# A change to a kernel

A Trainium2 kernel in raw Bass. Each change is traced through the code before it is run; then its result is given, and at the end why.

## The inputs

From the reference program:

~~~python
kernel_name = 'mk_xattn_seq_d2_seqx_r4_06a0a1'
~~~

The reference program's inputs, by name, type and shape:

~~~text
x: float32 [8, 100, 512]
ctx_2048: float32 [8, 361, 512]
mask_BxS2_bf1: bool [8, 361]
L0_xattn_ln1_scale: float32 [512]
L0_xattn_ln1_offset: float32 [512]
L0_xattn_wq1: float32 [512, 2048]
L0_xattn_bq1: float32 [2048]
L0_xattn_wk1: float32 [512, 2048]
L0_xattn_bk1: float32 [2048]
L0_xattn_wv1: float32 [512, 2048]
L0_xattn_bv1: float32 [2048]
L0_xattn_wo1: float32 [2048, 512]
L0_xattn_bo1: float32 [512]
L0_xattn_bias_k1: float32 [1, 1, 16, 128]
L0_xattn_bias_v1: float32 [1, 1, 16, 128]
L0_xattn_ln2_scale: float32 [512]
L0_xattn_ln2_offset: float32 [512]
L0_xattn_wq2: float32 [512, 2048]
L0_xattn_bq2: float32 [2048]
L0_xattn_wk2: float32 [512, 2048]
L0_xattn_bk2: float32 [2048]
L0_xattn_wv2: float32 [512, 2048]
L0_xattn_bv2: float32 [2048]
L0_xattn_wo2: float32 [2048, 512]
L0_xattn_bo2: float32 [512]
L0_xattn_bias_k2: float32 [1, 1, 16, 128]
L0_xattn_bias_v2: float32 [1, 1, 16, 128]
L0_xattn_ln_mlp_scale: float32 [512]
L0_xattn_ln_mlp_offset: float32 [512]
L0_xattn_w_fc1: float32 [512, 2048]
L0_xattn_b_fc1: float32 [2048]
L0_xattn_w_fc2: float32 [2048, 512]
L0_xattn_b_fc2: float32 [512]
L1_xattn_ln1_w: float32 [512]
L1_xattn_ln1_b: float32 [512]
L1_xattn_q_w: float32 [512, 512]
L1_xattn_q_b: float32 [512]
L1_xattn_k_w: float32 [512, 512]
L1_xattn_k_b: float32 [512]
L1_xattn_v_w: float32 [512, 512]
L1_xattn_v_b: float32 [512]
L1_xattn_cproj_w: float32 [512, 512]
L1_xattn_cproj_b: float32 [512]
L1_xattn_ln2_w: float32 [512]
L1_xattn_ln2_b: float32 [512]
L1_xattn_fc_w: float32 [512, 2048]
L1_xattn_fc_b: float32 [2048]
L1_xattn_proj_w: float32 [2048, 512]
L1_xattn_proj_b: float32 [512]
~~~

## The kernel

This version passes the check below. Parts that the changes do not touch are left out, as marked.

~~~python
from contextlib import ExitStack
import concourse.bass as bass
from concourse import mybir
ALU = mybir.AluOpType
ACT = mybir.ActivationFunctionType
F32 = mybir.dt.float32
F32R = mybir.dt.float32r
U8 = mybir.dt.uint8
P = 128
BATCH, LQ, LK, D = 8, 100, 361, 512
NB = BATCH // 2
ROWS = NB * LQ
LT = LK + 1
DC = D // P
TC = 3
# ... lines 16 to 18 left out
HG = 4
HD1 = 32
FF = 16
# ... lines 22 to 25 left out
GN = 16
# ... lines 27 to 30 left out
STAGE = 3
MS = 4
NF = 2 * FF
NS = 2 * 16
# ... lines 35 to 54 left out
def tails(n):
# ... lines 56 to 64 left out
        elif u in (5, 6):
# ... lines 66 to 74 left out
    if 0 < G < GN and u == 0:
        items.append(("q", G, 3))
    if G + 1 < GN and u >= 13:
# ... lines 78 to 87 left out
T_ATT1 = 304
def job_list():
# ... lines 90 to 95 left out
    for G in range(GN):
        for h in range(HG):
            if G + 1 < GN:
                add(16 * G + 11 + h // 2, "q", G + 1, h)
                add(16 * G + 13 + h, "k", G + 1, h)
            if G + 1 < GN:
# ... lines 102 to 104 left out
    for h in range(HG):
        add(257 + h, "v", GN - 1, h)
    add(260, "a", 1)
    add(260, "b", 0)
    for h in range(HG):
        add(261 + max(0, h - 1), "o", GN - 1, h)
# ... lines 111 to 117 left out
    for j in range(4):
        add(T_MLP[0] + NF - 1 + j // 2, "1q", j)
        add(T_ATT1 + 14, "1c", 0, j)
        add(T_ATT1 + 30, "1c", 1, j)
    F = NF
    for t in (("a", F), ("a", F + 1), ("b", F), ("a", F + 2)):
        add(T_ATT1 + 20, *t)
# ... lines 125 to 128 left out
    return [(due, key) for due, _, key in sorted(jobs)]
JOBS = job_list()
JOB = {key: j for j, (_, key) in enumerate(JOBS)}
IN_W1 = {("a", 1): 0, ("b", 0): 1, ("a", 2): 2, **{("1c", 1, j): j for j in range(4)}}
IN_M = [key for _, key in JOBS if key not in IN_W1 and key[0] != "k"]
M_AT = {key: i for i, key in enumerate(IN_M)}
def jobs_due(step):
    return sum(due <= step for due, _ in JOBS)
def sum_step(un):
    G, k = divmod(un, 16)
# ... lines 139 to 148 left out
for i_ in range(2, 4 * GN):
# ... lines 150 to 153 left out
MASK_DUE = [296, 297] + [T_ATT1 + 4 * (b - 1) + 1 for b in range(2, BATCH)]
def build(nc, T, out):
    col = column_table()
    norms = [("L0_xattn_ln1_scale", "L0_xattn_ln1_offset"), ("L0_xattn_ln2_scale", "L0_xattn_ln2_offset"),
             ("L0_xattn_ln_mlp_scale", "L0_xattn_ln_mlp_offset"), ("L1_xattn_ln1_w", "L1_xattn_ln1_b"),
# ... lines 159 to 164 stand in the diff
        def sb(name, shape, dt, at=None, skip=0):
            size = 4 if dt != U8 else 1
            for s in shape[1:]:
                size *= s
            if at is None:
                where = place["next"]
                place["next"] += (size + 31) // 32 * 32
            else:
                where = at + skip
            place[name] = where
            assert where + size <= 229344, (name, where + size)
            return nc.alloc_sbuf_tensor_at(name, shape, dt, offset=where)
        U = sb("U", [P, 2, DC * HG * ROWS], F32R)
        pT = sb("pT", [P, 2, 2, TC * ROWS], F32R)
        qT = sb("qT", [P, 2, HG * ROWS], F32R)
# ... lines 180 to 183 left out
        stage = sb("stage", [P, STAGE, D], F32)
        ctxT = sb("ctxT", [P, 2, 2, TRA], F32R)
        kT = sb("kT", [P, 2, 2, LT], F32R)
# ... lines 187 to 189 left out
        tmp = sb("tmp", [P, 2, ROWS], F32)
# ... lines 191 to 199 left out
        ctxT_raw = sb("ctxT_raw", [P, 2, 2, TRA], F32, place["ctxT"])
        ctxN_raw = sb("ctxN_raw", [P, DC, 2, PW], F32, place["ctxN"])
        hT1 = sb("hT1", [P, 2, DC * ROWS], F32R, place["qT"])
        HT = [hT0, hT1]
        ln_q = [sb("ln_q0", [P, DC, ROWS], F32, place["hT"]), sb("ln_q1", [P, DC, ROWS], F32, place["qT"])]
        ln_c = [sb("ln_c0", [P, DC, ROWS], F32, place["hT"], 4 * DC * ROWS),
                sb("ln_c1", [P, DC, ROWS], F32, place["qT"], 4 * DC * ROWS)]
        part = [sb("part0", [P, 2, 2, ROWS], F32R, place["pT"]),
                sb("part1", [P, 2, 2, ROWS], F32R, place["U"], 25600)]
        gtmp = [sb("gtmp0", [P, 2, ROWS], F32, place["pT"], 16 * ROWS),
                sb("gtmp1", [P, 2, ROWS], F32, place["U"], 25600 + 16 * ROWS)]
        kring_raw = sb("kring_raw", [P, HG, 2, D], F32, place["kring"])
        w1 = sb("w1", [P, 4, 2, D], F32R, place["ctxN"])
        w1_raw = sb("w1_raw", [P, 4, 2, D], F32, place["ctxN"])
        mask_u8 = sb("mask_u8", [P, 2, 364], U8, place["ctxN"], 16384)
        q3 = sb("q3", [3 * HD1, 2, HG, 4 * LQ], F32R, place["U"])
        k3 = sb("k3", [3 * HD1, 2, HG, LT], F32R, place["U"], 12800)
        v1 = sb("v1", [P, 2, 2, TC * D], F32R, place["U"], 25600)
# ... lines 218 to 224 stand in the diff
        V_BANK = [5, 6, 7, 5]
        O_LAST = [5, 6, 7, 4]
        ACC = [2, 3, 4, 7]
        K1_BANK, X1_BANK, A1_BANK = 0, 1, 6
# ... lines 229 to 231 left out
        def sem(name):
            return ctx.enter_context(nc.semaphore(name))
        S.cols_in = sem("cols_in")
        S.ident_cleared = sem("ident_cleared")
        S.ident_ready = sem("ident_ready")
        S.mean_ready = sem("mean_ready")
        S.prob_cleared = sem("prob_cleared")
        S.extra_a = sem("extra_a")
        S.extra_ready = sem("extra_ready")
        S.eps_ready = sem("eps_ready")
        S.w_hi = sem("w_hi")
        S.w_ready = sem("w_ready")
        S.q_mm = sem("q_mm")
        S.k_mm = sem("k_mm")
        S.s_mm = sem("s_mm")
        S.t_mm = sem("t_mm")
        S.u_mm = sem("u_mm")
        S.v_mm = sem("v_mm")
        S.o_mm = sem("o_mm")
        S.q_hi = sem("q_hi")
        S.q_lo = sem("q_lo")
        S.k_hi = sem("k_hi")
        S.k_lo = sem("k_lo")
        S.k_col = sem("k_col")
        S.nm_ready = sem("nm_ready")
        S.exp_ready = sem("exp_ready")
        S.rden_ready = sem("rden_ready")
        S.p_ready = sem("p_ready")
        S.pt_hi = sem("pt_hi")
        S.pt_lo = sem("pt_lo")
        S.p0_copied = sem("p0_copied")
        S.u_hi = sem("u_hi")
        S.u_lo = sem("u_lo")
        S.v_tmp = sem("v_tmp")
        S.v_hi = sem("v_hi")
        S.v_lo = sem("v_lo")
        S.x_add = sem("x_add")
        S.ln_sum = sem("ln_sum")
        S.ln_mean = sem("ln_mean")
        S.ln_cent = sem("ln_cent")
        S.ln_sq = sem("ln_sq")
        S.ln_ss = sem("ln_ss")
        S.ln_var = sem("ln_var")
        S.ln_std = sem("ln_std")
        S.ln_rstd = sem("ln_rstd")
        S.ln_cs = sem("ln_cs")
        S.ln_y = sem("ln_y")
        S.ln_hi = sem("ln_hi")
        S.ln_lo = sem("ln_lo")
        S.up_mm = sem("up_mm")
        S.dn_mm = sem("dn_mm")
        S.m_mm = sem("m_mm")
        S.m_gelu = sem("m_gelu")
        S.m_hi = sem("m_hi")
        S.m_lo = sem("m_lo")
        S.m_add = sem("m_add")
        S.q1_mm = sem("q1_mm")
        S.q1_hi = sem("q1_hi")
        S.q1_lo = sem("q1_lo")
        S.p1_cleared = sem("p1_cleared")
        S.mask_a = sem("mask_a")
        S.mask_ready = sem("mask_ready")
        S.k1_mm = sem("k1_mm")
        S.k1_hi = sem("k1_hi")
        S.k1_lo = sem("k1_lo")
        S.v1_mm = sem("v1_mm")
        S.v1_hi = sem("v1_hi")
        S.v1_lo = sem("v1_lo")
        S.s1_mm = sem("s1_mm")
        S.nm1_ready = sem("nm1_ready")
        S.exp1_ready = sem("exp1_ready")
        S.rden1_ready = sem("rden1_ready")
        S.p1_ready = sem("p1_ready")
        S.p1_act = sem("p1_act")
        S.t1_mm = sem("t1_mm")
        S.pt1_hi = sem("pt1_hi")
        S.pt1_lo = sem("pt1_lo")
# ... lines 309 to 315 stand in the diff
        S.k1w_lo = sem("k1w_lo")
        S.v1w_in = sem("v1w_in")
        S.v1w_hi = sem("v1w_hi")
        S.v1w_lo = sem("v1w_lo")
        S.c_mm = sem("c_mm")
        S.c_add = sem("c_add")
        S.cT_hi = sem("cT_hi")
        S.cT_lo = sem("cT_lo")
        S.cN_hi = sem("cN_hi")
        S.cN_lo = sem("cN_lo")
        S.x_in = [sem(f"x_in{k}") for k in range(2)]
        S.w_in = [sem(f"w_in{k}") for k in range(STAGE)]
        S.ctxT_in = [sem(f"ctxT_in{k}") for k in range(2)]
        S.ctxN_in = [sem(f"ctxN_in{k}") for k in range(DC)]
        S.p0_in = [sem(f"p0_in{b}") for b in range(NB)]
        S.mask_in = [sem(f"mask_in{k}") for k in range(2)]
        S.qs_out = [sem(f"qs_out{k}") for k in range(2)]
        S.qm_in = [sem(f"qm_in{k}") for k in range(2)]
        S.out_saved = [sem(f"out_saved{k}") for k in range(2)]
        def f32(ap):
            return ap.bitcast(F32)
# ... lines 337 to 346 left out
        def released(key):
            kind = key[0]
            if kind == "q":
                return S.q_mm, HG * key[1] + key[2] + 1
            if kind == "v":
                return S.v_mm, HG * key[1] + key[2] + 1
            if kind == "o":
                return S.o_mm, DC * key[1] + DC
            if kind == "a":
                return S.up_mm, key[1] + 1
            if kind == "b":
                return S.dn_mm, key[1] + 1
            if kind == "1q":
                return S.q1_mm, 4 + key[1] + 1
            return S.c_mm, DC
        def source_of(key):
            kind = key[0]
            if kind in "qkvo":
                return T["w" + kind][stage_of(key[1])[1], HG * (key[1] % HG) + key[2]]
            if kind in "ab":
                return T["f" + kind][key[1] // NF, key[1] % FF]
            return T[kind][key[-1]]
        def hT_c(hT, p_, c):
            return hT[:, p_, c * ROWS:(c + 1) * ROWS]
        def x_c(half, c):
            return xT[:, half, c * ROWS:(c + 1) * ROWS]
# ... lines 373 to 380 left out
        def p_rows(t, h):
            return t.rearrange("p (t n) -> p t n", t=TC)[:, :, h * LQ:(h + 1) * LQ]
        def turned(bank_):
            return bank_[:, 0:TC * LQ].rearrange("p (t n) -> p t n", t=TC)
# ... lines 385 to 388 left out
        def col_c(name, c):
            return cols[:, col[name] + c:col[name] + c + 1]
        def ctxT_c(i, c, t0=0, t1=LT):
            return [ctxT[:, i % 2, p_, c * LT + t0:c * LT + t1] for p_ in range(2)]
# ... lines 393 to 398 left out
        def x_complete(li):
# ... lines 400 to 405 left out
            return S.c_add, DC * (li - 7)
# ... lines 407 to 415 left out
            return 0, 64 + 32 * (Q - 4)
        def o_bank(G, c):
# ... lines 418 to 427 stand in the diff
        def q1_bank(Q):
            return bank[Q % 2 if Q < 4 else X1_BANK][:, 0:ROWS]
# ... lines 430 to 436 stand in the diff
        block = ctx.enter_context(nc.Block())
        @block.sync
        def _(sp):
            loaded = [0]
            def load_jobs(upto):
                for j in range(loaded[0], min(upto, len(JOBS))):
                    if j >= STAGE:
                        sp.wait_ge(S.w_ready, j - STAGE + 1)
                    sp.dma_start(stage[:, j % STAGE, :], source_of(JOBS[j][1])).then_inc(S.w_in[j % STAGE], 16)
                    loaded[0] = j + 1
            def load_ctxT(i):
                if i >= 2:
                    before = i - 2
                    if before < 4 * GN:
                        sp.wait_ge(S.k_mm, HG * before + HG)
                    else:
                        sp.wait_ge(S.k1_mm, 4 * (before - 4 * GN) + 4)
                        sp.wait_ge(S.v1_mm, TC * (before - 4 * GN) + TC)
                batch = stage_of(i // NB)[0] * NB + i % NB if i < 4 * GN else i - 4 * GN
                sp.dma_start(ctxT_raw[:, i % 2, 1, :], T["ctx"][batch, :, NAT:NAT + TRA]).then_inc(S.ctxT_in[i % 2], 16)
# ... lines 457 to 462 left out
            def spread_p0(r):
                G, b = divmod(r, NB)
# ... lines 465 to 469 left out
            def save_q(Q):
                half, j = divmod(Q, 4)
                sp.wait_ge(S.q1_lo, Q + 1)
                for p_ in range(2):
                    k = qs_of(Q)[0]
                    sp.dma_start(q_dram[half * NB:(half + 1) * NB, :, p_, j, :].rearrange("b p n -> p b n"),
                                 f32(qs[k][:, p_, :]).rearrange("p (b n) -> p b n", b=NB)).then_inc(S.qs_out[k], 16)
            def load_q(b):
                sp.wait_ge(S.qs_out[0], 64 if b < NB else 192)
                sp.wait_ge(S.qs_out[1], 64)
                if b < 2:
                    sp.wait_ge(S.o_mm, DC * GN)
                else:
                    sp.wait_ge(S.s1_mm, HEADS * (b - 1))
                for k, q_part, _ in PARTS3:
                    sp.dma_start(f32(q3[k * HD1:(k + 1) * HD1, b % 2]),
                                 q_dram[b, :, q_part].rearrange("(i r) j n -> r i (j n)", i=HG))\
# ... lines 487 to 500 stand in the diff
                if b >= NB:
# ... lines 502 to 509 stand in the diff
                sp.wait_ge(S.dn_mm, 1)
                for j in range(4):
# ... lines 512 to 516 left out
            def load_mask(b):
                if b < 2:
                    sp.wait_ge(S.v_tmp, HG * GN)
# ... lines 520 to 523 left out
            def save_out(half, c):
                sp.wait_ge(S.m_add, DC * (2 + half) + c + 1)
                sp.dma_start(out[half, :, c * ROWS:(c + 1) * ROWS], x_c(half, c)).then_inc(S.out_saved[half], 16)
            sp.dma_start(xT[:, 0], T["x"][0]).then_inc(S.x_in[0], 16)
            load_jobs(1)
            load_ctxT(0)
            sp.dma_start(cols[:], T["cols"]).then_inc(S.cols_in, 16)
            load_jobs(STAGE)
            load_jobs(STAGE + 2)
            load_ctxT(1)
            load_jobs(len([key for due, key in JOBS if due < 0]))
# ... lines 535 to 537 left out
            for n in range(NU + NTAIL):
                load_jobs(jobs_due(n - 1) + STAGE)
                if n % 4 == 0 and n // 4 + 1 in range(2, 4 * GN):
                    load_ctxT(n // 4 + 1)
# ... lines 542 to 544 left out
                if n % 4 == 3 and 0 <= n // 4 - 1 < 4 * GN:
                    spread_p0(n // 4 - 1)
            for F in range(NF):
                load_jobs(jobs_due(T_MLP[0] + F - 1) + STAGE)
                if F in (2, 3):
                    load_ctxT(4 * GN + F - 2)
# ... lines 551 to 556 left out
            load_jobs(jobs_due(T_MLP[0] + NF) + STAGE)
            for Q in range(4):
                save_q(Q)
# ... lines 560 to 579 stand in the diff
                if F - FF in range(DC):
                    save_out(0, F - FF)
            load_jobs(len(JOBS))
            for c in range(DC):
# ... lines 584 to 587 left out
        def _(pool):
# ... lines 589 to 592 left out
            def place_free(key):
                kind = key[0]
                if key in (("a", 1), ("b", 0), ("a", 2)):
                    pool.wait_ge(S.u_mm, NU)
                elif kind == "1c" and key[1] == 1:
                    pool.wait_ge(S.v1_mm, BATCH * TC)
                elif kind == "k":
                    if key[1] >= 1:
                        pool.wait_ge(S.k_mm, 16 * (key[1] - 1) + 12 + key[2] + 1)
                elif M_AT[key] >= MS:
                    pool.wait_ge(*released(IN_M[M_AT[key] - MS]))
            def split(j):
                key = JOBS[j][1]
                src = stage[:, j % STAGE, :]
                hi, lo = place_of(key)
                pool.wait_ge(S.w_in[j % STAGE], 16 * (j // STAGE + 1))
# ... lines 609 to 612 left out
            def convert_mask(b):
                if b < 2:
                    pool.wait_ge(S.v_lo, HG * GN)
# ... lines 616 to 618 left out
                mask = mask_off[0:LQ, b % 2, 1:LT]
# ... lines 620 to 631 left out
            def second_context(b):
                split_context(4 * GN + b)
            def norm_sum(li):
                half = norm_half(li)
# ... lines 636 to 639 left out
                nc.gpsimd.tensor_tensor(dst, x_c(half, 0), x_c(half, 1), ALU.add).then_inc(S.ln_sum, 1)
                for c in (2, 3):
                    pool.wait_ge(S.ln_sum, 3 * li + c - 4)
                    nc.gpsimd.tensor_tensor(dst, dst, x_c(half, c), ALU.add).then_inc(S.ln_sum, 1)
# ... lines 644 to 652 left out
            def norm_scale(li):
                k = norm_buffer(li)
                pool.wait_ge(S.ln_rstd, 2 * li + 2)
                for c in range(DC):
                    y = ln_c[k][:, c, :]
# ... lines 658 to 664 stand in the diff
            extra += [(s7 + 0.3, 0, norm_sum, 7), (s7 + 2.9, 0, norm_square_sum, 7), (s7 + 6.6, 0, norm_scale, 7),
                      (s8 + 0.95, 0, norm_sum, 8),
                      (s8 + 4.6, 0, norm_square_sum, 8), (s8 + 8.6, 0, norm_scale, 8)]
            extra.sort(key=lambda e: e[:2])
            done = 0
            for j in range(len(JOBS)):
                while done < len(extra) and extra[done][0] < JOBS[j][0]:
                    extra[done][2](extra[done][3])
# ... lines 673 to 675 left out
        def _(pe):
# ... lines 677 to 709 left out
            def queries(G, h):
                key = ("q", G, h)
                tile_ready(key)
                if h == 0:
# ... lines 714 to 717 left out
                    elif G == 1:
# ... lines 719 to 725 left out
            def keys(n):
# ... lines 727 to 733 left out
                for c in range(DC):
# ... lines 735 to 737 left out
                    mm = split_mms(bank[n % 2][:, 0:LT], w_cols(key, c), ctxT_c(i, c), c == 0, c == DC - 1)
                mm.then_inc(S.k_mm, 1)
            def logits(n):
# ... lines 741 to 750 left out
                split_mms(bank[2 + n % 2][0:LQ, 0:LT], [qT[:, p_, a:a + LQ] for p_ in range(2)],
                          [kT[:, n % 2, p_, :] for p_ in range(2)], True, True).then_inc(S.s_mm, 1)
# ... lines 753 to 795 left out
            def project(G, c):
                for h in range(HG):
# ... lines 798 to 806 left out
                    elif h == 0 and G < GN - 1:
                        pe.wait_ge(S.x_add, DC * G + c)
                    elif h == 0 and c == DC - 1:
# ... lines 810 to 813 left out
            def up(f):
# ... lines 815 to 818 left out
                elif f == NF:
                    pe.wait_ge(S.k1_lo, NS)
                elif f == NF + 1:
# ... lines 822 to 832 left out
            def down(f):
# ... lines 834 to 837 left out
                if f == 0:
                    pe.wait_ge(S.nm_ready, NU)
                    pe.wait_ge(S.x_add, DC * GN)
                elif f == NF:
                    pe.wait_ge(S.c_add, 2 * DC)
                    pe.wait_ge(S.pt1_lo, NU1)
                elif f % FF == 0:
# ... lines 845 to 852 left out
            def queries1(Q):
                half, j = divmod(Q, 4)
                key = ("1q", j)
                tile_ready(key)
                if j == 0:
                    norm_ready(6 + half)
                if half == 0:
# ... lines 860 to 868 left out
            def values1(b, t, chunks):
                i = 4 * GN + b
                if chunks[0] == 0:
                    if b == 0 and t == 0:
                        pe.wait_ge(S.v1w_hi, 4)
                        pe.wait_ge(S.v1w_lo, 4)
                        pe.wait_ge(S.ln_cent, DC * 7)
                    elif b == 0 and t == 2:
# ... lines 877 to 884 stand in the diff
                    mm = split_mms(v1_bank(b, t)[0:TK[t], :], ctxT_c(i, c, t * P, t * P + TK[t]),
                                   two(w1[:, c]), c == 0, c == DC - 1)
                if c == DC - 1:
                    mm.then_inc(S.v1_mm, 1)
            def keys1(s, chunks):
                b, j = divmod(s, 4)
                i = 4 * GN + b
                if chunks[0] == 0:
                    if b == 0:
                        pe.wait_ge(S.k1w_hi, j + 1)
                        pe.wait_ge(S.k1w_lo, j + 1)
                    if j == 0:
                        pe.wait_ge(S.cT_hi, 2 * i + 2)
                        pe.wait_ge(S.cT_lo, 2 * i + 2)
                    if s == 0:
                        pe.wait_ge(S.q1_lo, 3)
                    else:
                        pe.wait_ge(S.k1_lo, s)
                for c in chunks:
                    w = [kring[:, j, p_, c * P:(c + 1) * P] for p_ in range(2)]
                    mm = split_mms(bank[K1_BANK][:, 0:LT], w, ctxT_c(i, c), c == 0, c == DC - 1)
                if c == DC - 1:
                    mm.then_inc(S.k1_mm, 1)
            def logits1(u):
# ... lines 909 to 915 stand in the diff
                    pe.wait_ge(S.nm1_ready, u - 1)
                else:
                    pe.wait_ge(S.m_add, 2 * DC)
                pe.matmul(bank[2 + u % 2][0:LQ, 0:LT], q3[:, b % 2, i, j * LQ:(j + 1) * LQ], k3[:, s % 2, i, :],
                          start=True, stop=True).then_inc(S.s1_mm, 1)
            def turn1(u):
# ... lines 922 to 927 left out
                for t in range(TC):
# ... lines 929 to 931 left out
            def value_sums1(s, t):
                b, j = divmod(s, 4)
                K = TK[t]
                if t == 0:
                    pe.wait_ge(S.pt1_hi, (s + 1) * HG)
                    pe.wait_ge(S.pt1_lo, (s + 1) * HG)
                    pe.wait_ge(S.v1_hi, (b + 1) * TC)
                    pe.wait_ge(S.v1_lo, (b + 1) * TC)
                    if s >= 1:
                        pe.wait_ge(S.y_lo, s)
                mm = split_mms(bank[A1_BANK][:, 0:ROWS],
                               [v1[0:K, b % 2, p_, t * D + j * P:t * D + (j + 1) * P] for p_ in range(2)],
                               [pT[0:K, s % 2, p_, t * ROWS:(t + 1) * ROWS] for p_ in range(2)],
                               t == 0, t == TC - 1)
                if t == TC - 1:
                    mm.then_inc(S.a_mm, 1)
            def project1(half, c):
# ... lines 949 to 962 stand in the diff
                mm.then_inc(S.c_mm, 1)
            pe.wait_ge(S.mean_ready, 1)
# ... lines 965 to 970 left out
            for n in range(NU + NTAIL):
# ... lines 972 to 983 left out
                for kind, G, k in tails(n):
                    if kind == "u":
                        value_sums(G, k)
                    elif kind == "v":
                        values(G, k)
                    elif kind == "o":
# ... lines 990 to 994 left out
            def mlp_steps(m):
                for F in range(NF):
                    if 1 <= F < NF - 1 and (m == 0 or F > 1):
                        up(NF * m + F + 1)
                    elif F == NF - 1 and m == 0:
# ... lines 1000 to 1008 left out
            keys1(0, range(DC))
            values1(0, 0, range(DC))
# ... lines 1011 to 1016 stand in the diff
                    if 0 <= u - LAG < NU1:
                        turn1(u - LAG)
                    if u < NU1:
                        logits1(u)
                    if s + AHEAD < NS and KEYS1[i]:
                        keys1(s + AHEAD, KEYS1[i])
                    if s >= BEHIND and i < TC:
                        value_sums1(s - BEHIND, i)
                    if v1_tile(s) and VALUES1[i]:
                        values1(*v1_tile(s), VALUES1[i])
                    if s == S_CPROJ:
# ... lines 1028 to 1030 left out
                if s == 1:
                    pe.wait_ge(S.v1_lo, TC)
# ... lines 1033 to 1035 left out
                if s == S_CPROJ + 2:
                    pe.wait_ge(S.c_add, DC)
                    norm_mean(8)
                if s == S_CPROJ + 6:
                    norm_var(8)
                if s == NS:
# ... lines 1042 to 1048 left out
        def _(act):
            def high(dst, src, bias=0.0):
                return nc.scalar.activation(dst, src, ACT.Identity, bias=bias)
# ... lines 1052 to 1056 left out
            def norm_scale(li, chunks=range(DC)):
                k = norm_buffer(li)
                for c in chunks:
                    act.wait_ge(S.ln_sq, DC * li + c + 1)
                    nc.scalar.activation(ln_c[k][:, c, :], ln_c[k][:, c, :], ACT.Identity,
                                         scale=col_c(norm_cols(li)[0], c)).then_inc(S.ln_cs, 1)
# ... lines 1063 to 1066 left out
            def norm_high(li, chunks=range(DC)):
                k = norm_buffer(li)
                for c in chunks:
                    act.wait_ge(S.ln_y, DC * li + c + 1)
                    high(hT_c(HT[k], 0, c), ln_c[k][:, c, :], col_c(norm_cols(li)[1], c)).then_inc(S.ln_hi, 1)
            def query_high(G, h):
                act.wait_ge(S.q_mm, HG * G + h + 1)
                high(qT[:, 0, h * ROWS:(h + 1) * ROWS], bank[M_BANK][:, 0:ROWS], head_col("bq", G, h))\
                    .then_inc(S.q_hi, 1)
            def key_high(n):
                act.wait_ge(S.k_mm, n + 1)
                high(kT[:, n % 2, 0, 1:LT], bank[n % 2][:, 1:LT], head_col("bk", n // 16, n % HG))\
                    .then_inc(S.k_hi, 1)
            def turned_high(n):
                r, h = divmod(n, HG)
                act.wait_ge(S.t_mm, n + 1)
                high(p_rows(pT[:, r % 2, 0, :], h), turned(bank[T_BANK])).then_inc(S.pt_hi, 1)
                if h == 0 and r >= 2:
                    act.wait_ge(S.p0_in[(r - 2) % NB], 16 * ((r - 2) // NB + 1))
                high(p0_row[0:1, r % 2, h * LQ:(h + 1) * LQ], bank[T_BANK][0:1, 0:LQ]).then_inc(S.p0_copied, 1)
            def exponent(n):
                act.wait_ge(S.nm_ready, n + 1)
                x, k = prob[0:LQ, n % PB, 0:LT], n % PB
                nc.scalar.activation(x, x, ACT.Exp, scale=-1.0, bias=nmax[0:LQ, k:k + 1],
                                     accum_out=denom[0:LQ, k:k + 1]).then_inc(S.exp_ready, 1)
            def value_sum_high(G, k):
                b, c = divmod(k, DC)
                act.wait_ge(S.u_mm, 16 * G + k + 1)
                high(u_rows(0, b, c), bank[U_BANK[c % 2]][:, 0:ROWS].rearrange("p (h n) -> p h n", h=HG))\
                    .then_inc(S.u_hi, 1)
            def value_high(G, h):
                act.wait_ge(S.v_tmp, HG * G + h + 1)
                high(v_out(0, h), tmp[:, h % 2, :], head_col("bv", G, h)).then_inc(S.v_hi, 1)
            def gelu_high(f):
                bias, _, gelu = mlp[f // NF]
# ... lines 1102 to 1104 left out
                elif f == NF:
                    act.wait_ge(S.a_mm, NS - 4)
# ... lines 1107 to 1110 left out
                nc.scalar.activation(g, bank[f % 2][:, 0:ROWS], gelu, bias=col_c(bias, f % FF))\
                    .then_inc(S.m_gelu, 1)
                act.wait_ge(S.m_gelu, f + 1)
                high(part[f // NF][:, f % 2, 0, :], g).then_inc(S.m_hi, 1)
            def query1_high(Q):
                half, j = divmod(Q, 4)
# ... lines 1117 to 1122 left out
                high(qs[k][:, 0, :], q1_bank(Q), col_c("L1_xattn_q_b", j))\
                    .then_inc(S.q1_hi, 1)
            def values1_high(b, t):
                act.wait_ge(S.v1_mm, b * TC + t + 1)
                high(v1[0:TK[t], b % 2, 0, t * D:(t + 1) * D], v1_bank(b, t)[0:TK[t], :]).then_inc(S.v1_hi, 1)
# ... lines 1128 to 1134 stand in the diff
                act.wait_ge(S.t1_mm, u + 1)
                high(p_rows(pT[:, s % 2, 0, :], i), turned(bank[T1_BANK[u % 2]])).then_inc(S.pt1_hi, 1)
            def exponent1(u):
                act.wait_ge(S.nm1_ready, u + 1)
                x, k = prob1[0:LQ, u % PB, 1:LT], u % PB
                nc.scalar.activation(x, x, ACT.Exp, scale=-1.0, bias=nmax[0:LQ, k:k + 1],
                                     accum_out=denom[0:LQ, k:k + 1]).then_inc(S.exp1_ready, 1)
            def normalise1(u):
                act.wait_ge(S.rden1_ready, u + 1)
                x, k = prob1[0:LQ, u % PB, 1:LT], u % PB
# ... lines 1145 to 1155 stand in the diff
            def key_weight_high(j):
                act.wait_ge(S.k1w_in, 64)
                high(kring[:, j, 0, :], kring_raw[:, j, 1, :]).then_inc(S.k1w_hi, 1)
            def context_high(i, halves=(0, 1)):
                act.wait_ge(S.ctxT_in[i % 2], 16 * (i // 2 + 1))
                for k in halves:
                    a = slice(k * HALF_T, (k + 1) * HALF_T)
                    high(ctxT[:, i % 2, 0, a], ctxT_raw[:, i % 2, 1, a]).then_inc(S.cT_hi, 1)
            def natural_high(un):
                c = un % DC
                act.wait_ge(S.ctxN_in[c], 16 * (un // DC + 1))
                high(ctxN[:, c, 0, :], ctxN_raw[:, c, 1, :]).then_inc(S.cN_hi, 1)
# ... lines 1168 to 1174 left out
            for n in range(NU + NTAIL):
# ... lines 1176 to 1192 left out
                for kind, G, k in tails(n):
                    if kind == "u":
                        value_sum_high(G, k)
                    elif kind == "v":
                        value_high(G, k)
                    elif kind == "q":
# ... lines 1199 to 1210 left out
            def mlp_steps(m):
                for F in range(NF):
                    if 1 <= F < NF - 1:
                        gelu_high(NF * m + F + 1)
                    elif F and m == 0:
# ... lines 1216 to 1220 left out
                    if m == 0 and F in (10, 11):
                        context_high(4 * GN + F - 10)
# ... lines 1223 to 1230 left out
                query1_high(Q)
            key1_high(0)
            values1_high(0, 0)
# ... lines 1234 to 1239 stand in the diff
                for i in range(HG):
                    u = s * HG + i
                    if s + AHEAD < NS and i == 2:
                        key1_high(s + AHEAD)
                    if s >= BEHIND and i == 3:
                        value_sum1_high(s - BEHIND)
# ... lines 1246 to 1263 left out
                if s == S_CPROJ + 3:
                    norm_square(8, (0, 1))
                if s == S_CPROJ + 4:
                    norm_square(8, (2, 3))
                if s == S_CPROJ + 6:
                    norm_std(8)
                    norm_scale(8)
                if s == S_CPROJ + 9:
                    norm_high(8, (0, 1))
                if s == S_CPROJ + 10:
                    norm_high(8, (2, 3))
                if s == NS:
# ... lines 1276 to 1279 left out
        def _(dve):
            def low(dst, src, bias, hi):
                return nc.vector.scalar_tensor_tensor(out=dst, in0=src, scalar=bias, in1=f32(hi),
                                                      op0=ALU.add, op1=ALU.subtract)
            def rest(dst, src, hi):
                return nc.vector.tensor_tensor(dst, src, f32(hi), ALU.subtract)
            def add_to_x(half, c, src, bias=None):
                x = x_c(half, c)
                if bias is None:
                    return nc.vector.tensor_tensor(x, x, src, ALU.add)
                return nc.vector.scalar_tensor_tensor(out=x, in0=src, scalar=col_c(bias, c), in1=x,
                                                      op0=ALU.add, op1=ALU.add)
            def norm_sum(li):
                half = norm_half(li)
# ... lines 1294 to 1297 left out
                nc.vector.tensor_tensor(dst, x_c(half, 0), x_c(half, 1), ALU.add).then_inc(S.ln_sum, 1)
                for c in (2, 3):
                    dve.wait_ge(S.ln_sum, 3 * li + c - 4)
                    nc.vector.tensor_tensor(dst, dst, x_c(half, c), ALU.add).then_inc(S.ln_sum, 1)
# ... lines 1302 to 1322 left out
            def norm_scale(li):
                k = norm_buffer(li)
                dve.wait_ge(S.ln_rstd, 2 * li + 2)
                for c in range(DC):
                    y = ln_c[k][:, c, :]
                    nc.vector.scalar_tensor_tensor(out=y, in0=y, scalar=col_c(norm_cols(li)[0], c),
# ... lines 1329 to 1335 left out
            def query_low(G, h):
                dve.wait_ge(S.q_hi, HG * G + h + 1)
                a = slice(h * ROWS, (h + 1) * ROWS)
                low(qT[:, 1, a], bank[M_BANK][:, 0:ROWS], head_col("bq", G, h), qT[:, 0, a]).then_inc(S.q_lo, 1)
# ... lines 1340 to 1354 left out
            def normalise(n):
# ... lines 1356 to 1359 left out
                x = prob[0:LQ, k, 0:LT]
                nc.vector.tensor_scalar(x, x, rden[0:LQ, k:k + 1], None, ALU.mult).then_inc(S.p_ready, 1)
            def turned_low(n):
                r, h = divmod(n, HG)
# ... lines 1364 to 1367 left out
            def value_sum_low(G, k):
                b, c = divmod(k, DC)
# ... lines 1370 to 1372 left out
            def value_add(G, h):
# ... lines 1374 to 1381 left out
                nc.vector.scalar_tensor_tensor(
                    out=tmp[:, h % 2, :].rearrange("p (b n) -> p b n", b=NB), in0=p0_all[:, :, h * LQ:(h + 1) * LQ],
# ... lines 1384 to 1386 left out
            def value_low(G, h):
                dve.wait_ge(S.v_hi, HG * G + h + 1)
                low(v_out(1, h), tmp[:, h % 2, :], head_col("bv", G, h), v_out(0, h)).then_inc(S.v_lo, 1)
            def projected(G, c):
                half, layer = stage_of(G)
                dve.wait_ge(S.o_mm, DC * G + c + 1)
                add_to_x(half, c, o_bank(G, c)[:, 0:ROWS], f"L0_xattn_bo{layer + 1}" if G % HG == 0 else None)\
# ... lines 1394 to 1397 left out
            def mlp_add(f):
                m, half = divmod(f // FF, 2)
                for c in range(DC):
# ... lines 1401 to 1404 left out
                    add_to_x(half, c, bank[ACC[c]][:, 0:ROWS], mlp[m][1]).then_inc(S.m_add, 1)
            def query1_low(Q):
                half, j = divmod(Q, 4)
                dve.wait_ge(S.q1_hi, Q + 1)
                k = qs_of(Q)[0]
                low(qs[k][:, 1, :], q1_bank(Q), col_c("L1_xattn_q_b", j), qs[k][:, 0, :]).then_inc(S.q1_lo, 1)
            def values1_low(b, t):
                dve.wait_ge(S.v1_hi, b * TC + t + 1)
                hi, lo = (v1[0:TK[t], b % 2, p_, t * D:(t + 1) * D] for p_ in range(2))
                rest(lo, v1_bank(b, t)[0:TK[t], :], hi).then_inc(S.v1_lo, 1)
            def key1_low(s):
                dve.wait_ge(S.k1_hi, s + 1)
                low(kT[:, s % 2, 1, :], bank[K1_BANK][:, 0:LT], col_c("L1_xattn_k_b", s % 4), kT[:, s % 2, 0, :])\
                    .then_inc(S.k1_lo, 1)
            def maximum1(u):
# ... lines 1420 to 1425 left out
                nc.vector.tensor_tensor_reduce(out=prob1[0:LQ, k, 1:LT], in0=bank[2 + u % 2][0:LQ, 1:LT],
                                               in1=mask_off[0:LQ, b % 2, 1:LT], scale=-SCALE1, scalar=FMAX,
# ... lines 1428 to 1433 left out
            def normalise1(u):
                k = u % PB
                dve.wait_ge(S.rden1_ready, u + 1)
                x = prob1[0:LQ, k, 1:LT]
                nc.vector.tensor_scalar(x, x, rden[0:LQ, k:k + 1], None, ALU.mult).then_inc(S.p1_ready, 1)
            def turned1_low(u):
                s, i = divmod(u, HG)
                dve.wait_ge(S.pt1_hi, u + 1)
                rest(p_rows(pT[:, s % 2, 1, :], i), turned(bank[T1_BANK[u % 2]]), p_rows(pT[:, s % 2, 0, :], i))\
# ... lines 1443 to 1449 stand in the diff
                rest(w1[:, j, 1, :], w1_raw[:, j, 1, :], w1[:, j, 0, :]).then_inc(S.v1w_lo, 1)
            def key_weight_low(j):
                dve.wait_ge(S.k1w_hi, j + 1)
                rest(kring[:, j, 1, :], kring_raw[:, j, 1, :], kring[:, j, 0, :]).then_inc(S.k1w_lo, 1)
            def projected1(half, c):
                dve.wait_ge(S.c_mm, DC * half + c + 1)
                add_to_x(half, c, bank[CPROJ_BANK[half][c]][:, 0:ROWS], "L1_xattn_cproj_b").then_inc(S.c_add, 1)
# ... lines 1457 to 1487 left out
            for n in range(NU + NTAIL):
# ... lines 1489 to 1509 left out
                for kind, G, k in tails(n):
                    if kind == "u":
# ... lines 1512 to 1517 left out
                    elif kind == "v":
# ... lines 1519 to 1522 left out
                    elif kind == "o":
# ... lines 1524 to 1542 left out
            def mlp_steps(m):
                for F in range(NF):
                    if 1 <= F < NF - 1:
                        gelu_low(NF * m + F + 1)
                    elif F and m == 0:
# ... lines 1548 to 1566 left out
                    if m == 0 and F in (12, 13):
                        context_low(4 * GN + F - 12, 0)
                        context_low(4 * GN + F - 12, 1)
            mlp_steps(0)
            for Q in range(1, 4):
                query1_low(Q)
            key1_low(0)
            values1_low(0, 0)
# ... lines 1575 to 1580 stand in the diff
                    if s == S_CPROJ and i > 0:
                        projected1(0, i - 1)
                    if u < NU1:
# ... lines 1584 to 1597 stand in the diff
                    projected1(0, 3)
                if s == 2:
                    norm_centre(7)
# ... lines 1601 to 1606 left out
                t = s - S_CPROJ
# ... lines 1608 to 1613 left out
                if s == NS:
# ... lines 1615 to 1619 left out
def kernel(**inputs):
# ... lines 1621 to 1633 left out
    rows = _np.zeros((BATCH, PW, D), _np.float32)
    rows[:, 1:LT] = ctx_in
    ctx_all = _np.zeros((BATCH, P, CTXW), _np.float32)
    ctx_all[:, :, 0:NAT] = rows.reshape(BATCH, TC, P, DC, P).transpose(0, 2, 3, 1, 4).reshape(BATCH, P, NAT)
    ctx_all[:, :, NAT:NAT + TRA] = rows[:, 0:LT].reshape(BATCH, LT, DC, P).transpose(0, 3, 2, 1)\
        .reshape(BATCH, P, TRA)
    host["ctx"] = ctx_all
    host["cols"] = _np.concatenate([a[name].reshape(-1, P).T for name, _ in COLUMNS], axis=1)
# ... lines 1642 to 1651 left out
    for name, value in host.items():
        value = _np.ascontiguousarray(value)
        arrays[f"in_{name}"] = value
        tensors[name] = nc.dram_tensor(f"in_{name}", value.shape, _mybir.dt.from_np(value.dtype),
                                       kind="ExternalInput").ap()
    out = nc.dram_tensor("out_0", (2, P, DC * ROWS), F32, kind="ExternalOutput").ap()
# ... lines 1658 to 1660 left out
    return _np.ascontiguousarray(y.reshape(BATCH, LQ, D))
~~~

## The check

Each version is built for the chip and then run in the instruction-level simulator with its race detector on. The run must end, and the outputs must be finite and agree with the reference within bounds. A version can fail by a data race, a semaphore race, a deadlock, NaN or inf, wrong values, a read of memory that it has not written, or a refusal by the build. The simulator fills memory that was never written with NaN and refuses most reads of bytes that still belong to an earlier tile.

## Change 1, to the kernel above

~~~diff
--- before.py
+++ after.py
@@ -159,6 +159,7 @@
              ("L1_xattn_ln2_w", "L1_xattn_ln2_b")]
     mlp = [("L0_xattn_b_fc1", "L0_xattn_b_fc2", ACT.Gelu),
            ("L1_xattn_fc_b", "L1_xattn_proj_b", ACT.Gelu_apprx_tanh)]
+    k_dram = nc.dram_tensor("k_parts", [NS, P, 2, LT], F32, kind="Internal").ap()
     q_dram = nc.dram_tensor("q_parts", [BATCH, P, 2, 4, LQ], F32, kind="Internal").ap()
     with ExitStack() as ctx:
         place = {"next": 16512}
@@ -218,7 +219,7 @@
         prob1 = sb("prob1", [P, PB, PW], F32, place["prob"])
         mask_off = sb("mask_off", [P, 2, LT], F32, place["prob"], 4608)
         qs = [sb("qs0", [P, 2, ROWS], F32R, place["lnb"]), sb("qs1", [P, 2, ROWS], F32R, place["prob"], 7520)]
-        attnT, heads_out = qT, qs[1]
+        attnT, heads_out = qT, [qs[1], sb("heads_out1", [P, 2, ROWS], F32R, place["tmp"])]
         bank = [ctx.enter_context(nc.psum_tensor(f"bank{i}", [P, 512], F32)) for i in range(8)]
         M_BANK, T_BANK = 5, 4
         U_BANK = [6, 7]
@@ -309,7 +310,8 @@
         S.a_mm = sem("a_mm")
         S.y_hi = sem("y_hi")
         S.y_lo = sem("y_lo")
-        S.at_in = sem("at_in")
+        S.at_in = [sem(f"at_in{k}") for k in range(2)]
+        S.k1_out = [sem(f"k1_out{k}") for k in range(2)]
         S.k3_in = [sem(f"k3_in{k}") for k in range(2)]
         S.k1w_in = sem("k1w_in")
         S.k1w_hi = sem("k1w_hi")
@@ -418,10 +420,10 @@
             return bank[O_LAST[c] if G == GN - 1 else M_BANK]
         KEYS1 = [[0, 1], [2, 3], [], []]
         VALUES1 = [[], [], [0, 1], [2, 3]]
-        AHEAD, BEHIND = 2, 2
-        S_CPROJ = NS // 2 + BEHIND
+        AHEAD, BEHIND = 3, 2
+        S_CPROJ = NS // 2 + BEHIND + 1
         S_Q1 = 10
-        CPROJ_BANK = [[1, 5, 1, 5], [5, 6, 2, 3]]
+        CPROJ_BANK = [[1, 1, 1, 1], [5, 6, 2, 3]]
         PARTS3 = [(0, 0, 0), (1, 0, 1), (2, 1, 0)]
         def ln_bank(li):
             return bank[X1_BANK if li in (7, 8) else M_BANK][:, 0:ROWS]
@@ -430,7 +432,7 @@
         def v1_bank(b, t):
             return bank[[5, 6, 1][t] if b == 0 else 5]
         def v1_tile(s):
-            b, t = divmod(s + 1, 4)
+            b, t = divmod(s + 2, 4)
             return (b, t) if t < TC and 1 <= b < BATCH else None
         def by_act(u):
             return u % HG == 1
@@ -487,14 +489,16 @@
                         .then_inc(S.qm_in[b % 2], 16)
             def save_k(s):
                 sp.wait_ge(S.k1_lo, s + 1)
+                sp.dma_start(k_dram[s], f32(kT[:, s % 2])).then_inc(S.k1_out[s % 2], 16)
+            def load_k(s):
+                sp.wait_ge(S.k1_out[s % 2], 16 * (s // 2 + 1))
                 if s >= 2:
                     sp.wait_ge(S.s1_mm, HG * (s - 2) + HG)
                 else:
                     sp.wait_ge(S.o_mm, DC * GN)
-                for i in range(HG):
-                    for k, _, k_part in PARTS3:
-                        sp.dma_start(f32(k3[k * HD1:(k + 1) * HD1, s % 2, i, :]),
-                                     f32(kT[i * HD1:(i + 1) * HD1, s % 2, k_part, :])).then_inc(S.k3_in[s % 2], 16)
+                for k, _, k_part in PARTS3:
+                    sp.dma_start(f32(k3[k * HD1:(k + 1) * HD1, s % 2]),
+                                 k_dram[s, :, k_part].rearrange("(i r) n -> r i n", i=HG)).then_inc(S.k3_in[s % 2], 16)
             def save_heads(t):
                 b, j = divmod(t, 4)
                 sp.wait_ge(S.y_lo, t + 1)
@@ -502,8 +506,8 @@
                     sp.wait_ge(S.c_mm, DC)
                 for i in range(HG):
                     r, a = slice(i * HD1, (i + 1) * HD1), j * ROWS + b % NB * LQ
-                    sp.dma_start(f32(attnT[r, :, a:a + LQ]), f32(heads_out[r, :, i * LQ:(i + 1) * LQ]))\
-                        .then_inc(S.at_in, 16)
+                    sp.dma_start(f32(attnT[r, :, a:a + LQ]), f32(heads_out[t % 2][r, :, i * LQ:(i + 1) * LQ]))\
+                        .then_inc(S.at_in[t % 2], 16)
             def load_values_weight():
                 sp.wait_ge(S.v_tmp, HG * GN)
                 sp.wait_ge(S.up_mm, 3)
@@ -560,20 +564,24 @@
             load_q(0)
             load_q(1)
             save_k(0)
+            save_k(1)
+            load_k(0)
             for s in range(NS + BEHIND):
-                if 1 <= s + AHEAD - 1 < NS:
+                if s + 1 < NS:
+                    load_k(s + 1)
+                if s + AHEAD - 1 < NS:
                     save_k(s + AHEAD - 1)
-                if s >= BEHIND + 1:
-                    save_heads(s - BEHIND - 1)
-                load_jobs(jobs_due(T_ATT1 + s - 1) + STAGE)
+                if s % 4 == 1 and s // 4 + 2 < BATCH:
+                    load_ctxT(4 * GN + s // 4 + 2)
                 if s % 4 == 2 and s // 4 + 2 < BATCH:
-                    load_ctxT(4 * GN + s // 4 + 2)
-                if s % 4 == 1 and s // 4 + 2 < BATCH:
                     load_mask(s // 4 + 2)
                 if s - 1 - S_Q1 in range(4):
                     save_q(4 + s - 1 - S_Q1)
                 if s % 4 == 3 and s // 4 + 1 in range(2, BATCH):
                     load_q(s // 4 + 1)
+                if s >= BEHIND + 1:
+                    save_heads(s - BEHIND - 1)
+                load_jobs(jobs_due(T_ATT1 + s - 1) + STAGE)
             save_heads(NS - 1)
             for F in range(NF):
                 load_jobs(jobs_due(T_MLP[1] + F - 1) + STAGE)
@@ -658,7 +666,7 @@
                     pool.wait_ge(S.ln_cs, DC * BY_POOL.index(li) + c + 1)
                     nc.gpsimd.tensor_tensor(y, y, lnb[:, 1, :], ALU.mult).then_inc(S.ln_y, 1)
             extra = [(due, 3, convert_mask, b) for b, due in enumerate(MASK_DUE)]
-            extra += [(T_ATT1 + 4 * (b - 2) + 2.5, 2, second_context, b) for b in range(2, BATCH)]
+            extra += [(T_ATT1 + 4 * (b - 2) + 2.2, 2, second_context, b) for b in range(2, BATCH)]
             for n0, li in LN_GROUP.items():
                 extra += [(n0 - 6.5, 0, norm_sum, li), (n0 + 3.6, 0, norm_square_sum, li), (n0 + 9.4, 0, norm_scale, li)]
             s7, s8 = T_ATT1, T_ATT1 + S_CPROJ
@@ -877,8 +885,6 @@
                         pe.wait_ge(S.q1_lo, 4)
                     elif b:
                         pe.wait_ge(S.v1_lo, TC * b + t)
-                    if b == 5 and t == 0:
-                        pe.wait_ge(S.c_add, DC)
                     pe.wait_ge(S.cT_hi, 2 * i + 2)
                     pe.wait_ge(S.cT_lo, 2 * i + 2)
                 for c in chunks:
@@ -909,7 +915,7 @@
                 s, i = divmod(u, HG)
                 b, j = divmod(s, 4)
                 if i == 0:
-                    pe.wait_ge(S.k3_in[s % 2], 16 * 12 * (s // 2 + 1))
+                    pe.wait_ge(S.k3_in[s % 2], 16 * 3 * (s // 2 + 1))
                 if u % HEADS == 0:
                     pe.wait_ge(S.qm_in[b % 2], 16 * 3 * (b // 2 + 1))
                 if u >= 2:
@@ -949,14 +955,12 @@
                 if c == 0:
                     for j in range(4):
                         tile_ready(("1c", half, j))
-                    pe.wait_ge(S.at_in, (half + 1) * 16 * 64)
+                    for k in range(2):
+                        pe.wait_ge(S.at_in[k], (half + 1) * 8 * 64)
                     if half == 0:
                         pe.wait_ge(S.q1_lo, 8)
                 elif half == 0:
-                    if c == 1:
-                        pe.wait_ge(S.v1_lo, 5 * TC)
-                    else:
-                        pe.wait_ge(S.c_add, c - 1)
+                    pe.wait_ge(S.c_add, c)
                 for j in range(4):
                     mm = split_mms(bank[CPROJ_BANK[half][c]][:, 0:ROWS], w_cols(("1c", half, j), c),
                                    [attnT[:, p_, j * ROWS:(j + 1) * ROWS] for p_ in range(2)], j == 0, j == 3)
@@ -1011,6 +1015,7 @@
             values1(0, 1, range(DC))
             keys1(1, range(DC))
             values1(0, 2, range(DC))
+            keys1(2, range(DC))
             for s in range(NS + BEHIND):
                 for i in range(HG):
                     u = s * HG + i
@@ -1128,7 +1133,7 @@
             def key1_high(s):
                 act.wait_ge(S.k1_mm, s + 1)
                 if s >= 2:
-                    act.wait_ge(S.k3_in[s % 2], 16 * 12 * (s // 2))
+                    act.wait_ge(S.k1_out[s % 2], 16 * (s // 2))
                 high(kT[:, s % 2, 0, :], bank[K1_BANK][:, 0:LT], col_c("L1_xattn_k_b", s % 4)).then_inc(S.k1_hi, 1)
             def turned1_high(u):
                 s, i = divmod(u, HG)
@@ -1145,11 +1150,11 @@
                 nc.scalar.activation(x, x, ACT.Identity, scale=rden[0:LQ, k:k + 1]).then_inc(S.p1_act, 1)
             def value_sum1_high(s):
                 act.wait_ge(S.a_mm, s + 1)
-                if s:
-                    act.wait_ge(S.at_in, 64 * s)
-                else:
+                if s >= 2:
+                    act.wait_ge(S.at_in[s % 2], 64 * (s // 2))
+                elif s == 0:
                     act.wait_ge(S.qs_out[1], 64)
-                high(heads_out[:, 0, :], bank[A1_BANK][:, 0:ROWS], col_c("L1_xattn_v_b", s % 4)).then_inc(S.y_hi, 1)
+                high(heads_out[s % 2][:, 0, :], bank[A1_BANK][:, 0:ROWS], col_c("L1_xattn_v_b", s % 4)).then_inc(S.y_hi, 1)
             def value_weight_high(j):
                 act.wait_ge(S.v1w_in, 64)
                 high(w1[:, j, 0, :], w1_raw[:, j, 1, :]).then_inc(S.v1w_hi, 1)
@@ -1234,6 +1239,7 @@
             values1_high(0, 1)
             key1_high(1)
             values1_high(0, 2)
+            key1_high(2)
             for s in range(NS + BEHIND):
                 if s == 5:
                     norm_std(7)
@@ -1443,7 +1449,8 @@
                     .then_inc(S.pt1_lo, 1)
             def value_sum1_low(s):
                 dve.wait_ge(S.y_hi, s + 1)
-                low(heads_out[:, 1, :], bank[A1_BANK][:, 0:ROWS], col_c("L1_xattn_v_b", s % 4), heads_out[:, 0, :])\
+                low(heads_out[s % 2][:, 1, :], bank[A1_BANK][:, 0:ROWS], col_c("L1_xattn_v_b", s % 4),
+                    heads_out[s % 2][:, 0, :])\
                     .then_inc(S.y_lo, 1)
             def value_weight_low(j):
                 dve.wait_ge(S.v1w_hi, j + 1)
@@ -1575,6 +1582,7 @@
             values1_low(0, 1)
             key1_low(1)
             values1_low(0, 2)
+            key1_low(2)
             for s in range(NS + BEHIND):
                 for i in range(HG):
                     u = s * HG + i
@@ -1584,14 +1592,14 @@
                         maximum1(u)
                     if s + AHEAD < NS and i == 2:
                         key1_low(s + AHEAD)
+                    if s >= BEHIND and i == 3:
+                        value_sum1_low(s - BEHIND)
                     if 0 <= u - 1 < NU1:
                         inverse1(u - 1)
                     if 0 <= u - 1 < NU1 and not by_act(u - 1):
                         normalise1(u - 1)
                     if 0 <= u - LAG < NU1:
                         turned1_low(u - LAG)
-                    if s >= BEHIND and i == 3:
-                        value_sum1_low(s - BEHIND)
                     if i == 0 and v1_tile(s - 1):
                         values1_low(*v1_tile(s - 1))
                 if s == S_CPROJ:
~~~

### Trace

1. Hunks, in order.
   - `k_dram` is a new DRAM buffer, [NS, P, 2, LT].
   - `heads_out` becomes two buffers, the second placed on `tmp`.
   - `S.at_in` becomes a pair, and `S.k1_out` is a new pair.
   - `AHEAD` goes 2→3, `S_CPROJ` 18→19, and `CPROJ_BANK[0]` becomes bank 1 four times.
   - `v1_tile` uses `s + 2`.
   - `save_k` writes DRAM; `load_k` reads it into `k3` with 3 DMAs.
   - `save_heads` uses `heads_out[t % 2]`.
   - The SP loop is reordered: `load_ctxT` moves to s%4==1 and `load_mask` to s%4==2, while `save_heads` and `load_jobs` go last.
   - Pool's `second_context` due time changes from 2.5 to 2.2.
   - PE drops the b==5 wait, counts 3 k3 DMAs, and changes the `project1` waits.
   - `keys1(2)`, `key1_high(2)` and `key1_low(2)` join the preamble.
   - ACT waits on `k1_out` and `at_in[s % 2]`.
   - DVE's `value_sum1_low` moves earlier within i==3.

2. Shapes of the DRAM trip. `kT[:, s % 2]` is [128, 2, 362], as is `k_dram[s]`. The load source `k_dram[s, :, k_part]` is [128, 362], rearranged to [32, 4, 362]. The destination `k3[k*32:(k+1)*32, s % 2]` is [32, 4, 362]. Row 32i+r reaches partition r, slot i, exactly as the old `kT[i * HD1:(i + 1) * HD1]` did. `k_dram` is F32, and both tile sides are viewed as F32, so nothing is cast.

3. Is DRAM read before it lands? The Trainium skill (DMA: Bandwidth & Descriptors) states that two DMAs are not ordered by sharing an issuing engine and that only the full semaphore count shows landed data. `load_k(s)` waits `k1_out[s % 2]` at 16*(s//2+1): 16 for s=0 and 1, 256 for s=31. Could another save fill the count? `load_k(s+1)` precedes `save_k(s+2)` in iteration s, and the next save of its own parity, s+3, is issued one iteration later. At s=10, `load_k(11)` waits `k1_out[1]` ≥ 96, with saves 1,3,5,7,9,11 issued and 13 not. The count is unambiguous.

4. Can `kT` be overwritten under `save_k`? `key1_high(s)` waits `k1_out[s % 2]` ≥ 16*(s//2), which means save s-2 is complete. `key1_low(s)` waits `k1_hi` s+1, hence the same. For s=2 that is 16, from `save_k(0)`, which SP issues before its loop. `save_k` itself waits `k1_lo` s+1, by which point both halves are written.

5. `k3` reuse: `load_k(s)` waits `s1_mm` ≥ 4(s-1), so the logits of s-2 are complete. `logits1` at i==0 waits 48*(s//2+1), matching 3 DMAs of 16 per load. The next same-parity load cannot start before those logits consumed it. First writes wait `o_mm` DC*GN, after the last read of `U`. `k3` ends at 12800+11584=24384, below `v1` at 25600.

6. Does three ahead stall a ring? `keys1(s+3)` at PE step s waits `k1_lo` s+3, supplied by `key1_low(s+2)` at DVE step s-1. ACT's `key1_high(s+3)` waits save s+1, issued in SP iteration s-1. `keys1(2)` in the preamble waits `k1_lo` ≥ 2, after `key1_low(1)`. SP reaches `save_k(0)` without needing `k1_mm` 3. At the end, `save_k(s+2)` stops at s=29 and `load_k(s+1)` at s=30. No cycle shows here.

7. Context timing. At s=5 SP loads batch 3, waiting `k1_mm` ≥ 8 (`keys1(7)`, PE step 4) and `v1_mm` ≥ 6 (`values1(1,2)`, with 4+2=6 → (1,2), also step 4). `keys1(8)` at PE step 5 needs batch 2, loaded at SP s=1 after `k1_mm` ≥ 4 from PE step 0. For the last, batch 7 loads at s=21, waiting `k1_mm` ≥ 24 (step 20) and `v1_mm` ≥ 18 (step 20); it is needed at step 25. Pool's due 2.2 keeps the same order beside 2.9, and 6.2 beside 6.6. The body of `split_context` is left out.

8. `v1` is now filled one step earlier; does it overwrite values in use? `values1(b,0)` runs at step 4b-2, i=2,3, and ACT writes `v1[b % 2]` only after its `v1_mm`. The last reader of batch b-2 is `value_sums1(4b-5)`, at step 4b-3, i=2. For b=2 that is t=3 at step 5, against values at step 6. The skill (TensorE) states that MATMULs start and complete in program order, so `v1_mm` covers the read. The PSUM tile in bank 5 is protected by `v1_lo` ≥ TC*b+t.

9. First projection on bank 1. Earlier users of bank 1 include `v1_bank(0,2)`, the half-1 queries and norm 7. `q1_lo` ≥ 8 at c==0 closes the queries, which themselves need norm 7. For c=1..3, `c_add` ≥ c is DVE's completion of the previous read. At step 19 DVE runs `projected1(0, i-1)` at the head of i=1,2,3, and PE issues c in turn if the left-out call uses i; each wait is met by the preceding c. `norm_mean(8)` waits `c_add` DC before using the bank. The removed b==5 and `5 * TC` waits guarded bank 5, which half 0 no longer uses.

10. `at_in` counts. Each parity has 8 saves of 64 per half: 512, then 1024. `save_heads(15)` is in SP iteration 18, before projection step 19. Save 16, in iteration 19, sits behind the printed `sp.wait_ge(S.c_mm, DC)`. In that iteration `load_k(20)`, `save_k(21)` and `load_q(5)` are already issued, so SP's block does not starve PE step 20. PE step 19 depends on `load_k(19)` from iteration 18.

11. Second heads buffer: `value_sum1_high(1)` waits only `a_mm`. Who last used `tmp`? The printed users are `value_add`, `value_high` and `value_low` of L0. `value_low` signals `v_lo`, needed by the last projections; `a_mm` 2 comes long after through attention. For s≥2, `at_in[s % 2]` ≥ 64*(s//2) means save s-2 finished reading. s=0 retains the `qs_out[1]` wait for `qs[1]`. Sizes agree: 2*400*4 bytes each, with no new space used.

12. SP reorder: does late `save_heads` close a cycle? ACT step s runs `value_sum1_high(s-2)`, needing save s-4, from iteration s-1. `load_q` at s=19 waits for `s1_mm` of batch 3 at most, already past. `save_q(4)` at s=11 comes before `save_heads(8)`, and its `q1_lo` does not need that save.

13. DVE move: `value_sum1_low(s-2)` at i==3 now precedes `inverse1(u-1)`. ACT's `value_sum1_high` stands at the head of its i==3 and needs `a_mm` from PE i==2. PE i==2 needs `nm1_ready` u-1 for u=4s+2, and transposes of earlier heads, none waiting for the inverse of 4s+2. Lines 1246 to 1263 are left out, but nothing printed that `value_sum1_low` waits for depends on the moved inverse.

14. No printed fault remains. The riskiest new access is the DRAM read in `load_k`, closed by `sp.wait_ge(S.k1_out[s % 2], 16 * (s // 2 + 1))`; next is the earlier `v1` overwrite, closed by PE order through `v1_mm`. The residual risk is left-out scheduling lines. The forecast is a pass.

Verdict before the run: it passes the check (chance of passing: 83 in 100).

### Result

The version failed with a data race.

~~~text
RaceCondition: Single-core race (core 0)
WRITE(heads_out1_93) without proper synchronization with prior op READ(mask_off_90) which is DVE instruction #2674, but this WRITE is only synchronized with DVE instructions through #2672.
Prior Instruction I-32216 : DVE TENSOR_TENSOR_REDUCE_ADD_MIN wait:S[t1_mm]>=13 out=[dt.float32@prob1_89_set+1:[[1152, 100], [1, 361]], dt.float32@stat_70_set:[[16, 100], [1, 1]]] in=[dt.float32@bank3_set+1:[[512, 100], [1, 361]], dt.float32@mask_off_90_set+1:[[724, 100], [1, 361]], 340282346638528860000000000000000000000, -0.1767766952966369] isa_opcode=174 verify=True op_name=TENSOR_TENSOR_REDUCE_ADD_MIN rd1_en=True subdim=0 shape=CustomDveShape.TTSS imm2=0.0 row=1 perf_max=0 stateful=False 
Current Instruction I-25567 : ACT Activation wait:S[a_mm]>=2 out=[dt.float32r@heads_out1_93_set:[[800, 128], [1, 400]]] in=[dt.float32@bank6_set:[[512, 128], [1, 400]], dt.float32@cols_65_set+245:[[264, 128], [1, 1]], 1, 0] func=ActivationFunctionType.Identity  update:S[y_hi]++1
~~~

## Trying a fix

The message's current line is ACT's `value_sum1_high(1)`: `a_mm>=2`, output `heads_out1`. The prior line is DVE's `maximum1`, reading `mask_off` and bank 3; ACT is synchronized only through DVE #2672, while that read is #2674. So `heads_out1` shares bytes with the mask. Step 11 checked only L0 users of `tmp`. `mask_off` covers `prob`+4608 to +7504, where `tmp` likely sits because `prob` likely has `prob1`'s 4608 bytes; 3200 bytes there would also enter `qs1` at +7520. The mask stays live through all attention steps, so a wait cannot cure the placement. The printed gaps in `U` are 1216 and 1024 bytes, too small. Both parities therefore use `qs[1]`, and reuse must wait for save s-1: `at_in[(s-1)%2]` at 64*((s+1)//2). The two semaphores, DRAM trip and look-ahead stay.

~~~diff
--- before.py
+++ after.py
@@ -220,5 +220,5 @@
         mask_off = sb("mask_off", [P, 2, LT], F32, place["prob"], 4608)
         qs = [sb("qs0", [P, 2, ROWS], F32R, place["lnb"]), sb("qs1", [P, 2, ROWS], F32R, place["prob"], 7520)]
-        attnT, heads_out = qT, [qs[1], sb("heads_out1", [P, 2, ROWS], F32R, place["tmp"])]
+        attnT, heads_out = qT, [qs[1], qs[1]]
         bank = [ctx.enter_context(nc.psum_tensor(f"bank{i}", [P, 512], F32)) for i in range(8)]
         M_BANK, T_BANK = 5, 4
@@ -1151,7 +1151,7 @@
             def value_sum1_high(s):
                 act.wait_ge(S.a_mm, s + 1)
-                if s >= 2:
-                    act.wait_ge(S.at_in[s % 2], 64 * (s // 2))
-                elif s == 0:
+                if s:
+                    act.wait_ge(S.at_in[(s - 1) % 2], 64 * ((s + 1) // 2))
+                else:
                     act.wait_ge(S.qs_out[1], 64)
                 high(heads_out[s % 2][:, 0, :], bank[A1_BANK][:, 0:ROWS], col_c("L1_xattn_v_b", s % 4)).then_inc(S.y_hi, 1)
~~~

The mask no longer shares bytes with a heads buffer, and save s-1 finishes before either half is rewritten. The counts for s=1, 2, 3 are 64, 64, 128. The new risk is a cycle: at step 19 ACT needs save 16, which SP likely holds for `c_mm` 4. PE reaches that through `c_add` 3, which DVE gives at the head of i==3, before its heads work. Left-out scheduling or another hidden race remains possible. Chance of passing: 79 in 100.

The patched version passed the check.

The run confirms that the placement on `tmp` was the fault and that the counts on the paired `at_in` hold; the patched version was not run on a chip. The patch cures the fault. It gives up the second heads buffer, so writing heads s no longer overlaps save s-1. The `tmp` address was a guess at left-out lines, and the cause marks it "likely". No other printed place needs mending.

## Why change 1 failed

The deciding rule comes from the message: two accesses by different engines to the same bytes, one of them a write, need a wait between them, whatever names the tensors carry. Before the change, `heads_out` was `qs[1]` alone. It starts at `prob`+7520, past the mask's end at 4608+2896=7504, and `act.wait_ge(S.at_in, 64 * s)` held each rewrite until the earlier saves had landed.

On a chip this race could give wrong values. The Trainium skill (architecture page) says engines synchronise only through semaphores and that unsynchronised access to the same memory is a hazard. Mask slot 1, still needed by batch 1, is probably overwritten too (not run).

The trace in hindsight. Step 11 failed. It asked "Who last used `tmp`?", considered only accesses under that name, closed on `v_lo`, and concluded "no new space used". It assumed that no other buffer overlies `tmp` during attention 1.

The declaration of `prob` is left out, but printed clues remained. `mask_off` (offset 4608) and `qs1` (7520) stack past `prob1`; 4608 is 3·384·4 bytes if `PB` is 3, and `rows` reshaped to `TC, P` gives `PW` 384. `convert_mask` waits `pool.wait_ge(S.v_lo, HG * GN)`, and `value_low`, which signals `v_lo`, reads `tmp`. Together these suggest that the mask reuses `tmp`. `maximum1` reads `mask_off` through every batch.

Step 8 contains a slip: "t=3 at step 5" should be s=3, since `TC` is 3 and t stops at 2. Its order still holds. Step 14 ranked the DRAM read and the `v1` overwrite as riskiest and missed the alias; the patched version keeps both and passed.

To carry over. When a change puts a new buffer at an old buffer's address, list every tensor whose byte range can reach it in the new phase, using offsets and the waits that guard those tensors, rather than only the uses under the old name.
